# A change to a kernel

A Trainium2 kernel in raw Bass. Each change is traced through the code before it is run; then its result is given, and at the end why.

## The inputs

From the reference program:

~~~python
kernel_name = 'mk_xattn_ffn_d2_seqx_r8_8385d3'
~~~

The reference program's inputs, by name, type and shape:

~~~text
x: float32 [32, 128, 128]
ctx_1024: float32 [32, 128, 128]
L0_xattn_Wq1: float32 [16, 128, 8]
L0_xattn_bq1: float32 [16, 8]
L0_xattn_Wk1: float32 [16, 128, 8]
L0_xattn_bk1: float32 [16, 8]
L0_xattn_Wv1: float32 [16, 128, 8]
L0_xattn_bv1: float32 [16, 8]
L0_xattn_Wo1: float32 [128, 128]
L0_xattn_bo1: float32 [128]
L0_xattn_ln1_g: float32 [128]
L0_xattn_ln1_b: float32 [128]
L0_xattn_Wq2: float32 [16, 128, 8]
L0_xattn_bq2: float32 [16, 8]
L0_xattn_Wk2: float32 [16, 128, 8]
L0_xattn_bk2: float32 [16, 8]
L0_xattn_Wv2: float32 [16, 128, 8]
L0_xattn_bv2: float32 [16, 8]
L0_xattn_Wo2: float32 [128, 128]
L0_xattn_bo2: float32 [128]
L0_xattn_ln2_g: float32 [128]
L0_xattn_ln2_b: float32 [128]
L0_xattn_W_ff1: float32 [128, 256]
L0_xattn_b_ff1: float32 [256]
L0_xattn_W_ff2: float32 [256, 128]
L0_xattn_b_ff2: float32 [128]
L0_xattn_ln3_g: float32 [128]
L0_xattn_ln3_b: float32 [128]
L0_ffn_router_w: float32 [4, 128, 4]
L0_ffn_router_b: float32 [4, 4]
L0_ffn_ln_g: float32 [4, 4, 128]
L0_ffn_ln_b: float32 [4, 4, 128]
L0_ffn_w1: float32 [4, 4, 128, 512]
L0_ffn_b1: float32 [4, 4, 512]
L0_ffn_w2: float32 [4, 4, 512, 128]
L0_ffn_b2: float32 [4, 4, 128]
L1_xattn_Wk: float32 [128, 128]
L1_xattn_bk: float32 [128]
L1_xattn_Wq: float32 [128, 128]
L1_xattn_bq: float32 [128]
L1_xattn_Wv: float32 [128, 128]
L1_xattn_bv: float32 [128]
L1_xattn_Wo: float32 [128, 128]
L1_xattn_bo: float32 [128]
L1_ffn_gate_W: float32 [128, 8]
L1_ffn_W1: float32 [8, 128, 64]
L1_ffn_b1: float32 [8, 64]
L1_ffn_W2: float32 [8, 64, 128]
L1_ffn_b2: float32 [8, 128]
L1_ffn_Ws1: float32 [128, 64]
L1_ffn_bs1: float32 [64]
L1_ffn_Ws2: float32 [64, 128]
L1_ffn_bs2: float32 [128]
L1_ffn_route_scale: float32 []
~~~

## The kernel

This version passes the check below. Parts that the changes do not touch are left out, as marked.

~~~python
from contextlib import ExitStack
import numpy as np
import concourse.bass as bass
from concourse import mybir
F32 = mybir.dt.float32
F32R = mybir.dt.float32r
BF16 = mybir.dt.bfloat16
ALU = mybir.AluOpType
ACT = mybir.ActivationFunctionType
AX_X = mybir.AxisListType.X
P = 128
GB = 4
GT = GB * P
# ... lines 14 to 18 left out
C_ID, C_MQ, C_MK, C_ONE, C_HEAD = 0, P, 2 * P, 3 * P, 4 * P
# ... lines 20 to 22 left out
def Names(**things):
    return type("Names", (), things)
def some(value):
    return not isinstance(value, int) or value > 0
def held(eng, value):
    return value if isinstance(value, int) else eng.snap(value)
def group(t, g):
    return t[:, bass.ds(g * GB, GB), :]
def seq(t, g, b):
    return t[:, bass.ds(g * GB + b, 1), :]
def over_groups(eng, groups, body):
    body(0, 0, True, False)
    body(1, 1, False, False)
    with eng.Fori(0, (groups - 4) // 2) as i:
        body(2 * i + 2, 0, False, False)
        body(2 * i + 3, 1, False, False)
    body(groups - 2, 0, False, False)
    body(groups - 1, 1, False, True)
def ln_sems(sem, name):
    return Names(stats=sem(name + "_stats"), aggr=sem(name + "_aggr"), var=sem(name + "_var"),
                           root=sem(name + "_root"), norm=sem(name + "_norm"))
ROOT_STEPS = 11
MAGIC = float(0x5F3759DF)
def inverse_root(dve, s, n, t):
# ... lines 47 to 62 left out
def ln_stats(dve, s, src, t):
    for b in range(GB):
        ins = dve.bn_stats(t.st[:, b, :], src(b))
    ins.then_inc(s.stats, 1)
def ln_aggregate(dve, s, n, t):
# ... lines 68 to 80 left out
def ln_apply(dve, s, n, src, dst, t):
    dve.wait_ge(s.root, ROOT_STEPS * (n + 1))
    for b in range(GB):
        ins = dve.tensor_scalar(dst(b), src(b), t.mean[:, b:b + 1], t.rs[:, b:b + 1],
                                ALU.subtract, ALU.mult)
    ins.then_inc(s.norm, 1)
def ln_vector(dve, s, n, src, dst, t, wait_dst=None):
    ln_stats(dve, s, src, t)
    ln_aggregate(dve, s, n, t)
    inverse_root(dve, s, n, t)
    if wait_dst:
        wait_dst()
    ln_apply(dve, s, n, src, dst, t)
def diagonal(t, n, step, width):
    return bass.AP(tensor=t.tensor, offset=t.offset, ap=[list(t.ap[0]), [step, n], [1, width]])
def ln_tiles(sb, name):
    t = Names(st=sb(name + "_st", [P, GB, 6], F32), h=sb(name + "_h", [P, GB], mybir.dt.int32))
    t.sum, t.dif, t.dev, t.sq, t.mean, t.ve, t.v, t.y0, t.y1, t.y2, t.rs, t.a, t.b = (
# ... lines 99 to 105 stand in the diff
    U0 = G0 * UNITS
    S0 = G0 * GB
    C0 = (ph - 1) * NG
    LI0 = 0 if ph == 0 else NG
    SCALE = float(HD) ** -0.5
    R = HU * (HD + 1)
    with ExitStack() as ctx:
        def sb(name, shape, dt):
            return ctx.enter_context(nc.sbuf_tensor(f"{name}_{ph}", shape, dt))
# ... lines 115 to 134 left out
        OT = sb("OT", [P, GT], F32)
        Z = sb("Z", [P, GB, P], F32)
        Z2 = sb("Z2", [P, GB, P], F32)
# ... lines 138 to 143 stand in the diff
                eng.wait_ge(s.li.norm, LI0 + g + 1)
            else:
                eng.wait_ge(s.xs_ready, g + 1)
        def after_next(g):
            return not isinstance(g, int) or g + 2 < NG
# ... lines 149 to 152 left out
        block = ctx.enter_context(nc.Block())
        if cross:
            @block.sync
            def _(sp):
                def load(g, par, first, last):
                    if some(C0 + g - 1):
                        sp.wait_ge(s.c_transposed, C0 + g - 1)
                    sp.dma_start(CS[:, par, :, :], ctx_dram[bass.ds(g * GB, GB), :, :].rearrange(
                        "b s d -> s b d")).then_inc(s.c_loaded[par], 16)
                over_groups(sp, NG, load)
        @block.tensor
        def _(pe):
            def transpose_ctx(g, par):
                pe.wait_ge(s.c_loaded[par], 8 * (C0 + g - par) + 16)
                if some(G0 + g):
                    pe.wait_ge(s.v_ready, G0 + g)
                for b in range(GB):
                    ins = pe.transpose(MA[:, b * P:(b + 1) * P], CS[:, par, b, :], K.ident)
# ... lines 171 to 177 stand in the diff
                for b in range(GB):
                    ins = pe.transpose(MA[:, b * P:(b + 1) * P], XS[:, par, b, :], K.ident)
# ... lines 180 to 186 stand in the diff
                pe.wait_ge(s.q_ready, G0 + g + 1)
                pe.matmul(MA, W[:, 1, :], CT[:, par, :], start=True, stop=True).then_inc(s.k_done, 1)
# ... lines 189 to 208 left out
            def scores(g, par, u):
# ... lines 210 to 228 left out
            def weigh(g, par, u):
                b, half = u // 2, u % 2
                pe.wait_ge(s.exp_done, U0 + UNITS * g + u + 1)
                if half == 0:
                    pe.wait_ge(s.ve_ready, S0 + GB * g + b + 1)
                    if some(S0 + GB * g + b):
                        pe.wait_ge(s.on_ready, S0 + GB * g + b)
# ... lines 236 to 239 left out
            def turn_output(g, b):
                pe.wait_ge(s.os_ready, S0 + GB * g + b + 1)
                for half in range(2):
                    ins = pe.transpose(OB[:, 2 * P + half * R:2 * P + (half + 1) * R], OS[:, b % 2, half, :],
                                       K.ident[0:R, 0:R])
# ... lines 245 to 251 stand in the diff
                ins.then_inc(s.o_transposed, 1)
            def project_out(g):
                pe.wait_ge(s.ot_ready, G0 + g + 1)
                for b in range(GB):
# ... lines 256 to 261 stand in the diff
            project_q(0, 0, False)
            project_k(0, 0)
            project_v(0, 0)
            rounded_scores(0, 0, 0)
            def body(g, par, first, last):
                for u in range(UNITS):
# ... lines 268 to 280 left out
                        project_v(g + 1, 1 - par)
                    if u % 2 and (u >= 3 or not first):
# ... lines 283 to 291 stand in the diff
                        weigh(g - 1, 1 - par, UNITS - 1)
# ... lines 293 to 301 stand in the diff
                act.wait_ge(s.c_transposed, C0 + g + 1)
                if some(G0 + g - 1):
                    act.wait_ge(s.v_done, G0 + g - 1)
                act.activation(CT[:, par, :], MA, ACT.Copy).then_inc(s.ct_ready, 1)
            def xt_copy(g, par):
# ... lines 307 to 309 left out
                act.activation(XT[:, par, :], MA, ACT.Copy).then_inc(s.xt_ready, 1)
# ... lines 311 to 342 left out
            def os_copy(g, b):
# ... lines 344 to 347 left out
                act.activation(OS[:, b % 2, :, :], OB[0:R, 0:2 * P].rearrange("p (a q) -> p a q", a=2),
                               ACT.Copy).then_inc(s.os_ready, 1)
            def ot_copy(g):
                act.wait_ge(s.o_transposed, G0 + g + 1)
                if some(G0 + g):
                    act.wait_ge(s.z_done, G0 + g)
                act.activation(OT[:, :], MA, ACT.Copy).then_inc(s.ot_ready, 1)
            def exps(g, u):
                U = U0 + UNITS * g + u
                act.wait_ge(s.st_done, U + 1)
                if some(U - 1):
                    act.wait_ge(s.pv_done, U - 1)
# ... lines 360 to 365 stand in the diff
            xt_copy(0, 0)
            q_bias(0, 0)
# ... lines 368 to 370 left out
            def body(g, par, first, last):
                for u in range(UNITS):
# ... lines 373 to 376 left out
                    if u == 2 and not first:
                        ot_copy(g - 1)
                    if u == 4 and not last:
# ... lines 380 to 386 stand in the diff
                        os_copy(g - 1, GB - 1)
                    if u in (2, 4, 6):
                        os_copy(g, u // 2 - 1)
                    if u == 6 and not last:
                        q_heads(g + 1, 1 - par)
# ... lines 392 to 397 stand in the diff
                return lambda b: seq(X, g, b)
            def apply_input(g, par):
                if some(G0 + g - 1):
                    dve.wait_ge(s.x_transposed, G0 + g - 1)
                if ph == 0:
                    if some(g - 1):
                        dve.wait_ge(s.y_copied, g - 1)
                ln_apply(dve, s.li, LI0 + g, input_source(g), lambda b: XS[:, par, b:b + 1, :], tin)
            def values(g, par):
                dve.wait_ge(s.v_done, G0 + g + 1)
                if some(S0 + GB * (g - 1)):
                    dve.wait_ge(s.ve_ready, S0 + GB * (g - 1))
                dve.tensor_tensor(V[:, par, :, :], MA.rearrange("p (b d) -> p b d", b=GB),
                                  bv.unsqueeze(1).to_broadcast([P, GB, P]), ALU.add).then_inc(s.v_ready, 1)
# ... lines 412 to 418 left out
            def normalise(g, par, b):
# ... lines 420 to 424 left out
                if b == 0:
                    if some(G0 + g - 1):
                        dve.wait_ge(s.o_transposed, G0 + g - 1)
                dve.tensor_tensor(On[:, par, b, :].rearrange("p (h d) -> p h d", h=NH), o[:, :, 0:HD],
                                  rden[:, b % 2, :].unsqueeze(2).to_broadcast([P, NH, HD]),
                                  ALU.mult).then_inc(s.on_ready, 1)
            def read_output(g):
                dve.wait_ge(s.z_done, G0 + g + 1)
                if not norm_out:
                    if some(g):
# ... lines 435 to 447 stand in the diff
                ln_apply(dve, s.lo, G0 + g, lambda b: Z2[:, b, :], lambda b: Z3[:, b, :], tout)
            dve.memset(Kb[:, :, :, :].rearrange("p a r t -> p (a r t)"), 0.0).then_inc(s.zeroed, 1)
            if norm_in:
                for g in range(2):
                    ln_stats(dve, s.li, input_source(g), tin)
# ... lines 453 to 457 left out
            def body(g, par, first, last):
                for u in range(UNITS):
# ... lines 460 to 466 left out
                    if norm_in and after_next(g):
                        if u == 0:
                            ln_stats(dve, s.li, input_source(g + 2), tin)
                            ln_aggregate(dve, s.li, LI0 + g + 2, tin)
                        if u == 1:
                            inverse_root(dve, s.li, LI0 + g + 2, tin)
# ... lines 473 to 495 stand in the diff
                if ph == 1:
                    if some(G0 + g - 1):
                        pool.wait_ge(s.x_transposed, G0 + g - 1)
                    pool.tensor_copy(XS[:, par, :, :], group(Y, g)).then_inc(s.xs_ready, 1)
                if ph == 0:
                    pool.wait_ge(s.li.norm, LI0 + g + 1)
                    pool.tensor_copy(group(Y, g), XS[:, par, :, :]).then_inc(s.y_copied, 1)
            def spread(g, par, b):
                n = S0 + GB * g + b
                pool.wait_ge(s.v_ready, G0 + g + 1)
# ... lines 506 to 508 left out
                for half in range(2):
                    out = diagonal(ve[:, half, :], HU, R + HD + 1, HD)
# ... lines 511 to 523 stand in the diff
                    pool.tensor_tensor(group(Y, g), Z4[:, :, :], shift.unsqueeze(1).to_broadcast([P, GB, P]),
                                       ALU.add).then_inc(s.y_written, 1)
                else:
                    when = held(pool, G0 + g + 1)
                    pool.wait_ge(s.passed, 1)
                    pool.wait_ge(s.z_read, when)
                    pool.tensor_tensor(group(X, g), Z[:, :, :], group(X, g), ALU.add).then_inc(s.z_added, 1)
            pool.memset(Qb[:, :, :, :].rearrange("p a r t -> p (a r t)"), 0.0).then_inc(s.zeroed, 1)
            pool.memset(VE[:, :, :, :, :].rearrange("p a b h c -> p (a b h c)"), 0.0).then_inc(s.zeroed, 1)
            pool.wait_ge(s.zeroed, 3 * (ph + 1))
# ... lines 534 to 540 left out
            def body(g, par, first, last):
                spread(g, par, 1)
# ... lines 543 to 549 stand in the diff
                spread(g, par, 3)
# ... lines 551 to 664 stand in the diff
    le = L[:, :, :].unsqueeze(3).to_broadcast([P, GB, E, E])
    dve.tensor_tensor(T.gt[:, :, :, :], lj, le, ALU.is_gt).then_inc(s.select, 1)
    dve.tensor_tensor(T.ge[:, :, :, :], lj, le, ALU.is_ge).then_inc(s.select, 1)
    dve.wait_ge(s.select, k + 2)
    dve.tensor_tensor(T.ge2[:, :, :, :], T.ge[:, :, :, :],
                      tri.rearrange("p (o e j) -> p o e j", o=1, e=E).to_broadcast([P, GB, E, E]),
                      ALU.mult).then_inc(s.select, 1)
    dve.wait_ge(s.select, k + 3)
    dve.tensor_tensor(T.beat[:, :, :, :], T.gt[:, :, :, :], T.ge2[:, :, :, :], ALU.max).then_inc(s.select, 1)
    dve.wait_ge(s.select, k + 4)
    dve.tensor_reduce(T.rank[:, :, :], T.beat[:, :, :, :], AX_X, ALU.add).then_inc(s.select, 1)
    dve.wait_ge(s.select, k + 5)
    dve.tensor_scalar(T.sel[:, :, :], T.rank[:, :, :], 1.5, None, ALU.is_lt).then_inc(s.select, 1)
    dve.wait_ge(s.select, k + 6)
def select_tiles(sb, E):
    t = Names()
    t.gt, t.ge, t.ge2, t.beat = (sb(f"sel_{x}", [P, GB, E, E], F32) for x in ("gt", "ge", "ge2", "beat"))
    t.rank, t.sel = sb("sel_rank", [P, GB, E], F32), sb("sel_sel", [P, GB, E], F32)
    return t
def experts(nc, ps, s, NG, X, Y, D, K):
    NL, E, FC = D.NL, D.E, D.FC
    F = FC * P
    with ExitStack() as ctx:
        def sb(name, shape, dt):
            return ctx.enter_context(nc.sbuf_tensor("moe_" + name, shape, dt))
# ... lines 690 to 701 left out
        muS, muSb = sb("muS", [P, GB, E], F32), sb("muSb", [P, GB, E], F32)
# ... lines 703 to 709 stand in the diff
            for l in range(NL):
                over_groups(eng, NG, lambda g, par, first, last: body(l, g, par, last))
# ... lines 712 to 728 left out
        def _(pe):
# ... lines 730 to 747 left out
            def up(l, g, par, e):
# ... lines 749 to 761 left out
            def down(l, g, e):
                k = E * (NG * l + g) + e
                if some(k - 1):
                    pe.wait_ge(s.combined, k - 1)
                pe.wait_ge(s.gelu_done, FC * (k + 1))
                for b in range(GB):
                    for c in range(FC):
                        ins = pe.matmul(YB[:, e % 2, b * P:(b + 1) * P], HT[:, e % 2, c, b * P:(b + 1) * P],
                                        D.w2[:, l, e, c, :], start=c == 0, stop=c == FC - 1)
                ins.then_inc(s.y_done, 1)
# ... lines 772 to 781 left out
            def body(l, g, par, last):
                nxt = following(l, g, last)
                for e in range(E):
                    if e + 1 < E:
                        up(l, g, par, e + 1)
                    elif nxt:
                        up(*nxt, 1 - par, 0)
                    down(l, g, e)
                    if e == 0 and nxt:
                        transposes(*nxt, 1 - par)
                    if e == 1 and nxt:
                        router(*nxt, 1 - par)
            layers(pe, body)
        @block.scalar
        def _(act):
# ... lines 797 to 822 left out
            def body(l, g, par, last):
                nxt = following(l, g, last)
                for e in range(E):
                    if e + 1 < E:
                        gelu(l, g, e + 1)
                    elif nxt:
                        gelu(*nxt, 0)
                    if e == 0 and nxt:
                        high(*nxt, 1 - par)
                    if e == 2 and nxt:
                        tanh(*nxt)
            layers(act, body)
        @block.vector
# ... lines 836 to 848 stand in the diff
                if some(FC * E * (n - 1)):
# ... lines 850 to 852 left out
            def gates(l, g, par):
# ... lines 854 to 858 left out
                dve.tensor_tensor(Ls[:, :, :], RB[:, 0:GB * E].rearrange("p (b e) -> p b e", b=GB),
                                  sd[:, :].unsqueeze(2).to_broadcast([P, GB, E]), ALU.mult).then_inc(s.r_read, 1)
                dve.wait_ge(s.r_read, n + 1)
                dve.wait_ge(s.mu_ready, n + 1)
                dve.tensor_tensor(L[:, :, :], Ls[:, :, :], muSb[:, :, :], ALU.add).then_inc(s.logits, 1)
# ... lines 864 to 872 left out
            def gates_end(l, g, par):
# ... lines 874 to 883 left out
                dve.tensor_reduce(SG[:, par, :], G[:, par, :, :], AX_X, ALU.add).then_inc(s.gsum_ready, 1)
            def combine(l, g, par, e):
# ... lines 886 to 893 left out
                for b in range(GB):
                    ins = dve.scalar_tensor_tensor(
                        out=seq(Y, g, b) if e == E - 1 else ACC[:, par, b:b + 1, :],
# ... lines 897 to 908 stand in the diff
                nxt = following(l, g, last)
                for e in range(E):
                    if e == 0 and nxt:
                        norm(*nxt, 1 - par)
# ... lines 913 to 915 left out
                    if e == 1 and nxt:
# ... lines 917 to 922 stand in the diff
            def norm(l, g):
                n = NG * l + g
                pool.wait_ge(s.ln.root, ROOT_STEPS * (n + 1))
                if some(n):
                    pool.wait_ge(s.r_read, n)
                pool.tensor_tensor(sd[:, :], tl.v[:, :], tl.rs[:, :], ALU.mult).then_inc(s.sd_ready, 1)
# ... lines 929 to 940 left out
            def begin(l, g, par):
                n = NG * l + g
                pool.wait_ge(s.gsum_ready, n + 1)
                when = held(pool, E * (n - 1))
# ... lines 945 to 959 left out
            def add_to_stream(g):
                when = held(pool, E * ((NL - 1) * NG + g + 1))
# ... lines 962 to 980 left out
def last_experts(nc, ps, s, NG, X, D, K, out):
    E, H = D.E, D.H
    C = E * H // P
    HW = (C + 1) * P
    with ExitStack() as ctx:
        def sb(name, shape, dt):
            return ctx.enter_context(nc.sbuf_tensor("last_" + name, shape, dt))
# ... lines 988 to 996 left out
        sm, rsm = sb("sm", [P, GB], F32), sb("rsm", [P, GB], F32)
        XB = sb("XB", [P, 2, GB, P], F32)
        O = sb("O", [P, 2, GB, P], F32)
        tl, T = ln_tiles(sb, "t"), select_tiles(sb, E)
# ... lines 1001 to 1003 left out
        block = ctx.enter_context(nc.Block())
        @block.sync
        def _(sp):
            def body(g, par, first, last):
                sp.wait_ge(s.o_ready, g + 1)
                sp.dma_start(out[bass.ds(g * GB, GB), :, :].rearrange("b s d -> s b d"), O[:, par, :, :])\
                  .then_inc(s.stored[par], 16)
            over_groups(sp, NG, body)
            sp.wait_ge(s.stored[0], 16 * (NG // 2))
            sp.wait_ge(s.stored[1], 16 * (NG // 2))
        @block.tensor
        def _(pe):
# ... lines 1016 to 1031 left out
            def up(g, par):
# ... lines 1033 to 1056 left out
            def down(g, par):
# ... lines 1058 to 1074 left out
            def body(g, par, first, last):
                spread_gates(g, par)
                if not last:
                    up(g + 1, 1 - par)
                down(g, par)
                if after_next(g):
                    start(g + 2, par)
                if not last:
                    transpose_gates(g + 1)
                if after_next(g):
                    router(g + 2, par)
            over_groups(pe, NG, body)
        @block.scalar
        def _(act):
# ... lines 1089 to 1126 left out
            def body(g, par, first, last):
                if not last:
                    gelu(g + 1, 1 - par)
                if after_next(g):
                    high(g + 2, par)
                if not last:
                    gates(g + 1, 1 - par)
                if after_next(g):
                    expo(g + 2)
            over_groups(act, NG, body)
        @block.vector
        def _(dve):
            def norm(g, par):
                def free():
                    if some(g - 1):
                        dve.wait_ge(s.x_transposed, g - 1)
# ... lines 1143 to 1205 left out
            def body(g, par, first, last):
                apply(g, par)
                if after_next(g):
                    norm(g + 2, par)
                if not last:
                    gates(g + 1)
                result(g, par)
                if after_next(g):
                    low(g + 2, par)
                if not last:
                    split_gates(g + 1, 1 - par)
            over_groups(dve, NG, body)
        @block.gpsimd
        def _(pool):
            def body(g, par, first, last):
                when = held(pool, g - 1)
                pool.wait_ge(s.passed, 1)
                if some(when):
                    pool.wait_ge(s.o_ready, when)
                pool.tensor_tensor(XB[:, par, :, :], group(X, g), D.bs2.unsqueeze(1).to_broadcast([P, GB, P]),
                                   ALU.add).then_inc(s.xb_ready, 1)
# ... lines 1227 to 1234 stand in the diff
LAST_SEMS = ("w_high w_split x_transposed xh_ready xl_ready r_done ex_ready ex_read sig_ready score_ready select "
             "ss_ready sm_ready rsm_ready gate_ready g_transposed gt_ready gl_ready g_spread gated h_done gelu_done "
             "y_done xb_ready o_ready")
ROWS = ["bv0", "bo0", "bv1", "bo1", "bv2", "bo2", "g1", "s1", "g2", "s2", "g3", "s3", "b_ff2", "bs2"]
COLS = [("bq", 3), ("bk", 3), ("b_ff1", 2), ("scale", 1)]
def build(nc, A, dims):
    NB, NL, E0, FC0, E1, H1 = dims
    NG = NB // GB
    with ExitStack() as ctx:
        def sb(name, shape, dt=F32):
            return ctx.enter_context(nc.sbuf_tensor(name, shape, dt))
        def sem(name):
            return ctx.enter_context(nc.semaphore(name))
        def sems(prefix, names):
            return Names(**{n: sem(prefix + n) for n in names.split()})
        X, Y = sb("X", [P, NB, P]), sb("Y", [P, NB, P])
# ... lines 1251 to 1255 left out
        wf1, wf2 = sb("wf1", [P, 2 * P]), sb("wf2", [P, 2, P])
        mrw, mrb = sb("mrw", [P, NL, E0]), sb("mrb", [P, NL * E0])
        mcol = sb("mcol", [P, (2 + FC0) * NL * E0])
        lw1, lw2, lws2 = sb("lw1", [P, E1 * H1 + P]), sb("lw2", [P, E1 * H1 // P, P]), sb("lws2", [P, P])
        lgw, lb1, lb2 = sb("lgw", [P, E1]), sb("lb1", [P, E1 * H1 // P + 1]), sb("lb2", [P, P])
# ... lines 1261 to 1276 stand in the diff
        for n, k in COLS:
            col[n] = cols[:, at:at + k]
            at += k
        NE = NL * E0
        K = Names(
            ident=const[:, C_ID:C_ID + P], ones=const[:, C_ONE:C_ONE + P], head=const[:, C_HEAD:C_HEAD + 4],
# ... lines 1283 to 1287 left out
        with nc.Block() as block:
            @block.sync
            def _(sp):
                loads = [(const, A.const), (X, A.x.rearrange("b s d -> s b d")), (wa, A.wa), (rows, A.rows),
                         (cols, A.cols), (wf1, A.wf1), (wf2, A.wf2)]
                for dst, src in loads:
                    sp.dma_start(dst[:], src).then_inc(early, 16)
                for dst, src in small:
                    sp.dma_start(dst[:], src).then_inc(later, 16)
            @block.vector
            def _(dve):
                dve.wait_ge(early, 16 * 7)
                dve.tensor_copy(cb[:, :], const[:, 0:3 * P]).then_inc(cast, 1)
                dve.wait_ge(cast, 1)
# ... lines 1302 to 1308 stand in the diff
                mw1, mw2, mb2 = (large.enter_context(nc.sbuf_tensor(n, list(w.shape), F32))
                                 for n, w in (("mw1", A.mw1), ("mw2", A.mw2), ("mb2", A.mb2)))
                with nc.Block() as block:
                    @block.sync
# ... lines 1313 to 1322 stand in the diff
                    shift=mcol[:, NE:2 * NE], b1=mcol[:, 2 * NE:], b2=mb2), K)
        last_experts(nc, ps, sl, NG, X, Names(
            E=E1, H=H1, w1=lw1[:, :], w2=lw2, ws2=lws2[:, :], gw=lgw[:, :], b1=lb1, b2=lb2[:, :],
            bs2=row["bs2"], scale=col["scale"], spread=const[:, C_END:]), K, A.out)
# ... lines 1327 to 1338 left out
def kernel(**inputs):
    import concourse.bacc as _bacc
    from concourse.bass_utils import run_bass_kernel_spmd as _run
    I = {k: np.asarray(v) for k, v in inputs.items()}
    x = I["x"]
    NB = x.shape[0]
    NL, E0, _, F0 = I["L0_ffn_w1"].shape
    FC0 = F0 // P
    E1, _, H1 = I["L1_ffn_W1"].shape
# ... lines 1348 to 1384 left out
    A = Names(**{k: nc.dram_tensor(k + "_d", v.shape, F32, kind="ExternalInput").ap()
                           for k, v in arrays.items()})
    A.out = nc.dram_tensor("out_d", x.shape, F32, kind="ExternalOutput").ap()
# ... lines 1388 to 1390 left out
~~~

## The check

Each version is built for the chip and then run in the instruction-level simulator with its race detector on. The run must end, and the outputs must be finite and agree with the reference within bounds. A version can fail by a data race, a semaphore race, a deadlock, NaN or inf, wrong values, a read of memory that it has not written, or a refusal by the build. The simulator fills memory that was never written with NaN and refuses most reads of bytes that still belong to an earlier tile.

## Change 1, to the kernel above

~~~diff
--- before.py
+++ after.py
@@ -99,7 +99,7 @@
         sb(f"{name}_{x}", [P, GB], F32)
         for x in ("sum", "dif", "dev", "sq", "mean", "ve", "v", "y0", "y1", "y2", "rs", "a", "b"))
     return t
-def attention(nc, ps, s, ph, NG, X, Y, W, bq, bk, bv, bo, gain, shift, ctx_dram, K, causal):
+def attention(nc, ps, s, ph, NG, X, Y, W, bq, bk, bv, bo, gain, shift, ctx_dram, K, causal, ff=None):
     cross = ctx_dram is not None
     norm_in, norm_out = ph != 1, ph != 2
     G0 = ph * NG
@@ -138,6 +138,12 @@
         Z3 = sb("Z3", [P, GB, P], F32)
         Z4 = sb("Z4", [P, GB, P], F32)
         tin, tout = ln_tiles(sb, "ti"), ln_tiles(sb, "to")
+        if ff:
+            YS = sb("YS", [P, 2, GB, P], F32)
+            YT = sb("YT", [P, GT], F32)
+            RT = sb("RT", [P, 2, GT], F32)
+            F, F2, F3, F4, F5 = (sb(n, [P, GB, P], F32) for n in ("F", "F2", "F3", "F4", "F5"))
+            tff = ln_tiles(sb, "tf")
         SA, ST, MA, OB = ps[:, 0:2, :], ps[:, 2:6, :], ps[:, 6, :], ps[:, 7, :]
         def wait_source(eng, g):
             if norm_in:
@@ -171,7 +177,9 @@
                 ins.then_inc(s.c_transposed, 1)
             def transpose_x(g, par):
                 wait_source(pe, g)
-                if cross:
+                if ff and some(g - 2):
+                    pe.wait_ge(s.yt_ready, g - 2)
+                elif cross:
                     pe.wait_ge(s.ct_ready, C0 + g + 1)
                 elif some(G0 + g):
                     pe.wait_ge(s.v_ready, G0 + g)
@@ -180,7 +188,9 @@
                 ins.then_inc(s.x_transposed, 1)
             def project_q(g, par, after_out):
                 pe.wait_ge(s.xt_ready, G0 + g + 1)
-                if after_out:
+                if ff and some(g - 2):
+                    pe.wait_ge(s.f_read, g - 2)
+                elif after_out:
                     pe.wait_ge(s.z_read, G0 + g - 1)
                 pe.matmul(MA, W[:, 0, :], XT[:, par, :], start=True, stop=True).then_inc(s.q_done, 1)
             def project_k(g, par):
@@ -245,7 +255,9 @@
                 ins.then_inc(s.ob_turned, 1)
             def transpose_out(g, par, next_x):
                 pe.wait_ge(s.on_ready, GB * (G0 + g + 1))
-                if next_x:
+                if ff and some(g):
+                    pe.wait_ge(s.relu, 2 * g - 1)
+                elif next_x:
                     pe.wait_ge(s.xt_ready, G0 + g + 3)
                 for b in range(GB):
                     ins = pe.transpose(MA[:, b * P:(b + 1) * P], On[:, par, b, :], K.ident)
@@ -256,6 +268,23 @@
                     ins = pe.matmul(MA[:, b * P:(b + 1) * P], OT[:, b * P:(b + 1) * P], W[:, 3, :],
                                     start=True, stop=True)
                 ins.then_inc(s.z_done, 1)
+            def ff_turn(f, par, bank_read, count):
+                pe.wait_ge(s.ys_ready, f + 1)
+                pe.wait_ge(bank_read, count)
+                for b in range(GB):
+                    ins = pe.transpose(MA[:, b * P:(b + 1) * P], YS[:, par, b, :], K.ident)
+                ins.then_inc(s.y_turned, 1)
+            def ff_up(f, c, bank_read, count):
+                pe.wait_ge(s.yt_ready, f + 1)
+                pe.wait_ge(bank_read, count)
+                pe.matmul(MA, ff.w1[:, c * P:(c + 1) * P], YT[:, :], start=True, stop=True).then_inc(s.up, 1)
+            def ff_down(f):
+                pe.wait_ge(s.relu, 2 * f + 2)
+                for b in range(GB):
+                    for c in range(2):
+                        ins = pe.matmul(MA[:, b * P:(b + 1) * P], RT[:, c, b * P:(b + 1) * P], ff.w2[:, c, :],
+                                        start=c == 0, stop=c == 1)
+                ins.then_inc(s.down, 1)
             if cross:
                 transpose_ctx(0, 0)
             transpose_x(0, 0)
@@ -283,9 +312,24 @@
                         turn_output(*sequence_before(g, u))
                     if u == 2 and not first:
                         transpose_out(g - 1, 1 - par, not last)
-                    if u == 3 and not first:
+                    feed = ff and some(g - 1)
+                    if u == 3 and feed:
+                        ff_up(g - 2, 1, s.z_read, G0 + g)
+                    scores(g, par, u)
+                    if u == 0 and feed:
+                        if last:
+                            ff_turn(g - 2, par, s.v_ready, G0 + g + 1)
+                        else:
+                            ff_turn(g - 2, par, s.ct_ready, C0 + g + 2)
+                    if u == 1 and feed:
+                        if last:
+                            ff_up(g - 2, 0, s.yt_ready, g - 1)
+                        else:
+                            ff_up(g - 2, 0, s.xt_ready, G0 + g + 2)
+                    if u == 2 and not first:
                         project_out(g - 1)
-                    scores(g, par, u)
+                    if u == 3 and feed:
+                        ff_down(g - 2)
                     if u > 0:
                         weigh(g, par, u - 1)
                     elif not first:
@@ -293,9 +337,21 @@
             over_groups(pe, NG, body)
             weigh(NG - 1, 1, UNITS - 1)
             turn_output(NG - 1, GB - 1)
-            pe.wait_ge(s.z_read, G0 + NG - 1)
+            if ff:
+                pe.wait_ge(s.f_read, NG - 2)
+            else:
+                pe.wait_ge(s.z_read, G0 + NG - 1)
             transpose_out(NG - 1, 1, False)
             project_out(NG - 1)
+            if ff:
+                for f in (NG - 2, NG - 1):
+                    if f == NG - 2:
+                        ff_turn(f, f % 2, s.z_read, G0 + NG)
+                    else:
+                        ff_turn(f, f % 2, s.f_read, f)
+                    ff_up(f, 0, s.yt_ready, f + 1)
+                    ff_up(f, 1, s.relu, 2 * f + 1)
+                    ff_down(f)
         @block.scalar
         def _(act):
             def ct_copy(g, par):
@@ -360,6 +416,16 @@
                 act.activation(PT[:, u % 2, :, :].rearrange("p h q -> p (h q)"),
                                ST[:, 2 * (u % 2):2 * (u % 2) + 2, :].rearrange("p a n -> p (a n)"),
                                ACT.Exp, scale=SCALE).then_inc(s.exp_done, 1)
+            def yt_copy(f):
+                act.wait_ge(s.y_turned, f + 1)
+                if some(f):
+                    act.wait_ge(s.up, 2 * f)
+                act.activation(YT[:, :], MA, ACT.Copy).then_inc(s.yt_ready, 1)
+            def relu(f, c):
+                act.wait_ge(s.up, 2 * f + c + 1)
+                if some(f):
+                    act.wait_ge(s.down, f)
+                act.activation(RT[:, c, :], MA, ACT.Relu, bias=ff.b1[:, c:c + 1]).then_inc(s.relu, 1)
             act.wait_ge(s.zeroed, 3 * (ph + 1))
             if cross:
                 ct_copy(0, 0)
@@ -380,7 +446,14 @@
                         q_bias(g + 1, 1 - par)
                     if u == 5 and not last:
                         k_bias(g + 1, 1 - par)
+                    feed = ff and some(g - 1)
+                    if u == 3 and feed:
+                        relu(g - 2, 1)
                     exps(g, u)
+                    if u == 0 and feed:
+                        yt_copy(g - 2)
+                    if u == 1 and feed:
+                        relu(g - 2, 0)
                     if u == 5 and not last:
                         k_heads(g + 1, 1 - par)
                     if u == 0 and not first:
@@ -392,6 +465,11 @@
             over_groups(act, NG, body)
             os_copy(NG - 1, GB - 1)
             ot_copy(NG - 1)
+            if ff:
+                for f in (NG - 2, NG - 1):
+                    yt_copy(f)
+                    relu(f, 0)
+                    relu(f, 1)
         @block.vector
         def _(dve):
             def input_source(g):
@@ -435,13 +513,26 @@
                         dve.wait_ge(s.z_added, g)
                 dve.tensor_tensor(Z[:, :, :], MA.rearrange("p (b d) -> p b d", b=GB),
                                   bo.unsqueeze(1).to_broadcast([P, GB, P]), ALU.add).then_inc(s.z_read, 1)
-                if norm_out:
-                    if ph == 0:
-                        dve.wait_ge(s.y_copied, g + 1)
-                    dve.wait_ge(s.z_read, G0 + g + 1)
-                    dve.tensor_tensor(Z2[:, :, :], Z[:, :, :], group(Y, g), ALU.add).then_inc(s.z_summed, 1)
-                    dve.wait_ge(s.z_summed, G0 + g + 1)
-                    ln_stats(dve, s.lo, lambda b: Z2[:, b, :], tout)
+            def add_residual(g):
+                if ph == 0:
+                    dve.wait_ge(s.y_copied, g + 1)
+                dve.wait_ge(s.z_read, G0 + g + 1)
+                dve.tensor_tensor(Z2[:, :, :], Z[:, :, :], group(Y, g), ALU.add).then_inc(s.z_summed, 1)
+                dve.wait_ge(s.z_summed, G0 + g + 1)
+                ln_stats(dve, s.lo, lambda b: Z2[:, b, :], tout)
+            def ff_read(f):
+                dve.wait_ge(s.down, f + 1)
+                dve.tensor_tensor(F[:, :, :], MA.rearrange("p (b d) -> p b d", b=GB),
+                                  ff.b2.unsqueeze(1).to_broadcast([P, GB, P]), ALU.add).then_inc(s.f_read, 1)
+            def ff_residual(f, par):
+                dve.wait_ge(s.f_read, f + 1)
+                dve.tensor_tensor(F2[:, :, :], F[:, :, :], YS[:, par, :, :], ALU.add).then_inc(s.f_summed, 1)
+                dve.wait_ge(s.f_summed, f + 1)
+                ln_stats(dve, s.lf, lambda b: F2[:, b, :], tff)
+            def ff_apply(f):
+                if some(f):
+                    dve.wait_ge(s.f_scaled, f)
+                ln_apply(dve, s.lf, f, lambda b: F2[:, b, :], lambda b: F3[:, b, :], tff)
             def apply_output(g):
                 if some(G0 + g):
                     dve.wait_ge(s.z_scaled, G0 + g)
@@ -473,23 +564,43 @@
                         if u == 2:
                             apply_input(g + 2, par)
                     if not first:
+                        if u == 2:
+                            read_output(g - 1)
+                        if u == 3 and norm_out:
+                            add_residual(g - 1)
+                        if u == 4 and norm_out:
+                            ln_aggregate(dve, s.lo, G0 + g - 1, tout)
+                        if u == 5 and norm_out:
+                            inverse_root(dve, s.lo, G0 + g - 1, tout)
+                    if u == 6 and not last:
+                        values(g + 1, 1 - par)
+                    if u == 6 and norm_out and not first:
+                        apply_output(g - 1)
+                    if ff and some(g - 1):
                         if u == 3:
-                            read_output(g - 1)
-                        if u == 5 and norm_out:
-                            ln_aggregate(dve, s.lo, G0 + g - 1, tout)
-                        if u == 6 and norm_out:
-                            inverse_root(dve, s.lo, G0 + g - 1, tout)
-                        if u == 7 and norm_out:
-                            apply_output(g - 1)
-                    if u == 7 and not last:
-                        values(g + 1, 1 - par)
+                            ff_read(g - 2)
+                        if u == 4:
+                            ff_residual(g - 2, par)
+                        if u == 6:
+                            ln_aggregate(dve, s.lf, g - 2, tff)
+                        if u == 7:
+                            inverse_root(dve, s.lf, g - 2, tff)
+                            ff_apply(g - 2)
             over_groups(dve, NG, body)
             normalise(NG - 1, 1, GB - 1)
             read_output(NG - 1)
             if norm_out:
+                add_residual(NG - 1)
                 ln_aggregate(dve, s.lo, G0 + NG - 1, tout)
                 inverse_root(dve, s.lo, G0 + NG - 1, tout)
                 apply_output(NG - 1)
+            if ff:
+                for f in (NG - 2, NG - 1):
+                    ff_read(f)
+                    ff_residual(f, f % 2)
+                    ln_aggregate(dve, s.lf, f, tff)
+                    inverse_root(dve, s.lf, f, tff)
+                    ff_apply(f)
         @block.gpsimd
         def _(pool):
             def source(g, par):
@@ -511,13 +622,39 @@
                     ins = pool.tensor_tensor(out, V[:, par, b, half * 64:half * 64 + 64].rearrange(
                         "p (h d) -> p h d", h=HU), K.ones[:, 0:64].rearrange("p (h d) -> p h d", h=HU), ALU.mult)
                 ins.then_inc(s.ve_ready, 1)
-            def output(g):
+            def ff_output(f):
+                pool.wait_ge(s.lf.norm, f + 1)
+                if some(f):
+                    pool.wait_ge(s.f_shifted, f)
+                pool.tensor_tensor(F4[:, :, :], F3[:, :, :], ff.gain.unsqueeze(1).to_broadcast([P, GB, P]),
+                                   ALU.mult).then_inc(s.f_scaled, 1)
+                pool.wait_ge(s.f_scaled, f + 1)
+                if some(f):
+                    pool.wait_ge(s.f_added, f)
+                pool.tensor_tensor(F5[:, :, :], F4[:, :, :], ff.shift.unsqueeze(1).to_broadcast([P, GB, P]),
+                                   ALU.add).then_inc(s.f_shifted, 1)
+                when = held(pool, f + 1)
+                pool.wait_ge(s.passed, 1)
+                pool.wait_ge(s.f_shifted, when)
+                pool.tensor_tensor(group(X, f), F5[:, :, :], group(X, f), ALU.add).then_inc(s.f_added, 1)
+            def output(g, par):
                 if norm_out:
-                    if some(G0 + g):
+                    if ff:
+                        if some(g):
+                            pool.wait_ge(s.ys_ready, g)
+                    elif some(G0 + g):
                         pool.wait_ge(s.y_written, G0 + g)
                     pool.wait_ge(s.lo.norm, G0 + g + 1)
                     pool.tensor_tensor(Z4[:, :, :], Z3[:, :, :], gain.unsqueeze(1).to_broadcast([P, GB, P]),
                                        ALU.mult).then_inc(s.z_scaled, 1)
+                    if ff:
+                        pool.wait_ge(s.z_scaled, G0 + g + 1)
+                        if some(g - 1):
+                            pool.wait_ge(s.f_summed, g - 1)
+                        pool.tensor_tensor(YS[:, par, :, :], Z4[:, :, :],
+                                           shift.unsqueeze(1).to_broadcast([P, GB, P]), ALU.add)\
+                            .then_inc(s.ys_ready, 1)
+                        return
                     when = held(pool, G0 + g + 1)
                     pool.wait_ge(s.passed, 1)
                     pool.wait_ge(s.z_scaled, when)
@@ -543,7 +680,7 @@
                 if ph == 1 and after_next(g):
                     source(g + 2, par)
                 if not norm_out and not first:
-                    output(g - 1)
+                    output(g - 1, 1 - par)
                 spread(g, par, 2)
                 if ph == 0 and after_next(g):
                     source(g + 2, par)
@@ -551,114 +688,14 @@
                 if not last:
                     spread(g + 1, 1 - par, 0)
                 if norm_out and not first:
-                    output(g - 1)
+                    output(g - 1, 1 - par)
+                if ff and some(g - 1):
+                    ff_output(g - 2)
             over_groups(pool, NG, body)
-            output(NG - 1)
-def feed_forward(nc, ps, s, NG, X, Y, W1, W2, b1, b2, gain, shift, K):
-    with ExitStack() as ctx:
-        def sb(name, shape, dt):
-            return ctx.enter_context(nc.sbuf_tensor("ff_" + name, shape, dt))
-        YS = sb("YS", [P, 2, GB, P], F32)
-        YT = sb("YT", [P, 2, GT], F32)
-        RT = sb("RT", [P, 2, 2, GT], F32)
-        Z = sb("Z", [P, 2, GB, P], F32)
-        Z2 = sb("Z2", [P, 2, GB, P], F32)
-        Z3 = sb("Z3", [P, GB, P], F32)
-        Z4 = sb("Z4", [P, GB, P], F32)
-        Z5 = sb("Z5", [P, GB, P], F32)
-        t1, t2 = ln_tiles(sb, "t1"), ln_tiles(sb, "t2")
-        block = ctx.enter_context(nc.Block())
-        @block.tensor
-        def _(pe):
-            def up(g, par):
-                pe.wait_ge(s.ys, g + 1)
-                if some(g - 1):
-                    pe.wait_ge(s.yt, g - 1)
-                for b in range(GB):
-                    ins = pe.transpose(ps[:, par, b * P:(b + 1) * P], YS[:, par, b, :], K.ident)
-                ins.then_inc(s.yT, 1)
-                pe.wait_ge(s.yt, g + 1)
-                if some(g):
-                    pe.wait_ge(s.relu, g)
-                for c in range(2):
-                    ins = pe.matmul(ps[:, 2 + c, :], W1[:, c * P:(c + 1) * P], YT[:, par, :], start=True, stop=True)
-                ins.then_inc(s.up, 1)
-            def down(g, par):
-                pe.wait_ge(s.relu, g + 1)
-                if some(g - 1):
-                    pe.wait_ge(s.z, g - 1)
-                for b in range(GB):
-                    for c in range(2):
-                        ins = pe.matmul(ps[:, 4 + par, b * P:(b + 1) * P], RT[:, par, c, b * P:(b + 1) * P],
-                                        W2[:, c, :], start=c == 0, stop=c == 1)
-                ins.then_inc(s.down, 1)
-            def body(g, par, first, last):
-                if not last:
-                    up(g + 1, 1 - par)
-                down(g, par)
-            up(0, 0)
-            over_groups(pe, NG, body)
-        @block.scalar
-        def _(act):
-            def body(g, par, first, last):
-                act.wait_ge(s.yT, g + 1)
-                if some(g - 1):
-                    act.wait_ge(s.up, g - 1)
-                act.activation(YT[:, par, :], ps[:, par, :], ACT.Copy).then_inc(s.yt, 1)
-                act.wait_ge(s.up, g + 1)
-                if some(g - 1):
-                    act.wait_ge(s.down, g - 1)
-                for c in range(2):
-                    ins = act.activation(RT[:, par, c, :], ps[:, 2 + c, :], ACT.Relu, bias=b1[:, c:c + 1])
-                ins.then_inc(s.relu, 1)
-            over_groups(act, NG, body)
-        @block.vector
-        def _(dve):
-            def read(g, par):
-                dve.wait_ge(s.down, g + 1)
-                if some(g - 1):
-                    dve.wait_ge(s.zadd, g - 1)
-                dve.tensor_tensor(Z[:, par, :, :], ps[:, 4 + par, :].rearrange("p (b d) -> p b d", b=GB),
-                                  b2.unsqueeze(1).to_broadcast([P, GB, P]), ALU.add).then_inc(s.z, 1)
-            def body(g, par, first, last):
-                read(g, par)
-                dve.wait_ge(s.zadd, g + 1)
-                def free():
-                    if some(g):
-                        dve.wait_ge(s.zscale, g)
-                ln_vector(dve, s.l1, g, lambda b: Z2[:, par, b, :], lambda b: Z3[:, b, :], t1, free)
-                dve.wait_ge(s.xadd, g + 1)
-                ln_vector(dve, s.l2, g, lambda b: seq(X, g, b), lambda b: seq(Y, g, b), t2)
-            over_groups(dve, NG, body)
-        @block.gpsimd
-        def _(pool):
-            def stage(g, par):
-                if some(g - 1):
-                    pool.wait_ge(s.yT, g - 1)
-                pool.tensor_copy(YS[:, par, :, :], group(Y, g)).then_inc(s.ys, 1)
-            def body(g, par, first, last):
-                if not last:
-                    stage(g + 1, 1 - par)
-                when = held(pool, g + 1)
-                pool.wait_ge(s.passed, 1)
-                pool.wait_ge(s.z, when)
-                pool.tensor_tensor(Z2[:, par, :, :], Z[:, par, :, :], group(Y, g), ALU.add).then_inc(s.zadd, 1)
-                pool.wait_ge(s.l1.norm, g + 1)
-                if some(g):
-                    pool.wait_ge(s.zshift, g)
-                pool.tensor_tensor(Z4[:, :, :], Z3[:, :, :], gain.unsqueeze(1).to_broadcast([P, GB, P]),
-                                   ALU.mult).then_inc(s.zscale, 1)
-                pool.wait_ge(s.zscale, g + 1)
-                if some(g):
-                    pool.wait_ge(s.xadd, g)
-                pool.tensor_tensor(Z5[:, :, :], Z4[:, :, :], shift.unsqueeze(1).to_broadcast([P, GB, P]),
-                                   ALU.add).then_inc(s.zshift, 1)
-                when = held(pool, g + 1)
-                pool.wait_ge(s.passed, 1)
-                pool.wait_ge(s.zshift, when)
-                pool.tensor_tensor(group(X, g), Z5[:, :, :], group(X, g), ALU.add).then_inc(s.xadd, 1)
-            stage(0, 0)
-            over_groups(pool, NG, body)
+            output(NG - 1, 1)
+            if ff:
+                ff_output(NG - 2)
+                ff_output(NG - 1)
 def select_two(dve, s, n, E, L, T, tri):
     k = 6 * n
     lj = L[:, :, :].unsqueeze(2).to_broadcast([P, GB, E, E])
@@ -703,7 +740,7 @@
         Ls, L = sb("Ls", [P, GB, E], F32), sb("L", [P, GB, E], F32)
         SL, S2 = sb("SL", [P, GB, E], F32), sb("S2", [P, GB], F32)
         Dl, TH, HG = (sb(x, [P, GB, E], F32) for x in ("Dl", "TH", "HG"))
-        tl, T = ln_tiles(sb, "t"), select_tiles(sb, E)
+        tl, t0, T = ln_tiles(sb, "t"), ln_tiles(sb, "t0"), select_tiles(sb, E)
         HB, YB, TP, RB = ps[:, 0:4, :], ps[:, 4:6, :], ps[:, 6, :], ps[:, 7, :]
         block = ctx.enter_context(nc.Block())
         def layers(eng, body):
@@ -836,13 +873,17 @@
         def _(dve):
             def norm(l, g, par):
                 n = NG * l + g
-                if l:
+                if not l:
+                    dve.wait_ge(s.l0.norm, g + 1)
+                else:
                     if some(E * (n - NG + 1)):
                         dve.wait_ge(s.combined, E * (n - NG + 1))
                 def free():
                     if some(n - 1):
                         dve.wait_ge(s.x_transposed, n - 1)
                 ln_vector(dve, s.ln, n, lambda b: seq(Y, g, b), lambda b: XS[:, par, b:b + 1, :], tl, free)
+            def first_norm(g):
+                ln_vector(dve, s.l0, g, lambda b: seq(X, g, b), lambda b: seq(Y, g, b), t0)
             def low(l, g, par):
                 n = NG * l + g
                 dve.wait_ge(s.xh_ready, n + 1)
@@ -897,12 +938,14 @@
                         in0=YB[:, e % 2, b * P:(b + 1) * P].unsqueeze(1), scalar=G[:, par, b, e:e + 1],
                         in1=ACC[:, par, b:b + 1, :], op0=ALU.mult, op1=ALU.add)
                 ins.then_inc(s.combined, 1)
+            first_norm(0)
             prepare(dve, 0)
             dve.wait_ge(s.fold_done, 1)
             dve.tensor_tensor(B1[:, :], RB[:, 0:NL * E * FC], D.b1, ALU.add).then_inc(s.fold_read, 1)
             dve.tensor_copy(RS[:, :], TP[:, 0:NL * E]).then_inc(s.fold_read, 1)
             norm(0, 0, 0)
             low(0, 0, 0)
+            first_norm(1)
             gates(0, 0, 0)
             gates_end(0, 0, 0)
             def body(l, g, par, last):
@@ -917,6 +960,8 @@
                         gates(*nxt, 1 - par)
                     if e == 2 and nxt:
                         gates_end(*nxt, 1 - par)
+                    if e == 2 and l == 0 and (not isinstance(g, int) or g + 2 < NG):
+                        first_norm(g + 2)
             layers(dve, body)
         @block.gpsimd
         def _(pool):
@@ -1227,8 +1272,8 @@
             over_groups(pool, NG, body)
 ATT_SEMS = ("zeroed c_transposed ct_ready x_transposed xt_ready q_done q_ready qx_ready k_done k_ready kx_ready "
             "v_done v_ready ve_ready sa_done max_done st_done exp_done pv_done os_ready ob_turned rden_ready "
-            "on_ready o_transposed ot_ready z_done z_read z_summed z_added z_scaled y_written y_copied xs_ready")
-FF_SEMS = "ys yT yt up relu down z zadd zscale zshift xadd"
+            "on_ready o_transposed ot_ready z_done z_read z_summed z_added z_scaled y_written y_copied xs_ready "
+            "ys_ready y_turned yt_ready up relu down f_read f_summed f_scaled f_shifted f_added")
 MOE_SEMS = ("w_scaled w_high w_split fold_done fold_read x_transposed xh_ready xl_ready r_done r_read sd_ready "
             "mus_ready mu_ready logits select sel_logits sel_sum delta_ready th_ready th_read gate_ready "
             "gsum_ready acc_step b2_scaled combined h_done gelu_done y_done x_added")
@@ -1261,16 +1306,14 @@
         ps = ctx.enter_context(nc.psum_tensor("ps", [P, 8, 512], F32))
         early, later, cast = sem("early"), sem("later"), sem("cast")
         sa = sems("a_", ATT_SEMS)
-        sa.li, sa.lo = ln_sems(sem, "a_li"), ln_sems(sem, "a_lo")
+        sa.li, sa.lo, sa.lf = ln_sems(sem, "a_li"), ln_sems(sem, "a_lo"), ln_sems(sem, "a_lf")
         sa.c_loaded = [sem("a_c_loaded0"), sem("a_c_loaded1")]
-        sf = sems("f_", FF_SEMS)
-        sf.l1, sf.l2 = ln_sems(sem, "f_l1"), ln_sems(sem, "f_l2")
         sm = sems("m_", MOE_SEMS)
-        sm.ln = ln_sems(sem, "m_ln")
+        sm.ln, sm.l0 = ln_sems(sem, "m_ln"), ln_sems(sem, "m_l0")
         sl = sems("l_", LAST_SEMS)
         sl.ln = ln_sems(sem, "l_ln")
         sl.stored = [sem("l_stored0"), sem("l_stored1")]
-        for s in (sa, sa.li, sa.lo, sf, sf.l1, sf.l2, sm, sm.ln, sl, sl.ln):
+        for s in (sa, sa.li, sa.lo, sa.lf, sm, sm.ln, sm.l0, sl, sl.ln):
             s.passed = cast
         row = {n: rows[:, i, :] for i, n in enumerate(ROWS)}
         col, at = {}, 0
@@ -1302,7 +1345,9 @@
         for ph in range(3):
             attention(nc, ps, sa, ph, NG, X, Y, wa[:, ph, :, :], col["bq"][:, ph:ph + 1],
                       col["bk"][:, ph:ph + 1], row[f"bv{ph}"], row[f"bo{ph}"],
-                      row[f"g{ph + 1}"], row[f"s{ph + 1}"], A.ctx if ph else None, K, ph == 0)
+                      row[f"g{ph + 1}"], row[f"s{ph + 1}"], A.ctx if ph else None, K, ph == 0,
+                      Names(w1=wf1, w2=wf2, b1=col["b_ff1"], b2=row["b_ff2"], gain=row["g3"], shift=row["s3"])
+                      if ph == 1 else None)
             if ph != 1:
                 continue
             with ExitStack() as large:
@@ -1313,10 +1358,6 @@
                     def _(sp):
                         for dst, src in ((mw1, A.mw1), (mw2, A.mw2), (mb2, A.mb2)):
                             sp.dma_start(dst[:], src).then_inc(later, 16)
-                feed_forward(nc, ps, sf, NG, X, Y, wf1, wf2, col["b_ff1"], row["b_ff2"], row["g3"], row["s3"], K)
-                with nc.Block() as block:
-                    @block.sync
-                    def _(sp):
                         sp.wait_ge(later, 16 * (len(small) + 3))
                 experts(nc, ps, sm, NG, X, Y, Names(
                     NL=NL, E=E0, FC=FC0, w1=mw1, w2=mw2, rw=mrw[:, :, :], rb=mrb, gain=mcol[:, 0:NE],
~~~

### Trace

1. The diff in its order.
- `attention` gains `ff=None`. Phase 1 gets it as a `Names` object built from wf1, wf2, b_ff1, b_ff2, g3 and s3.
- New SBUF tensors under `if ff`: YS (two slots), YT, RT, F to F5 and the tff tiles.
- PE waits change in `transpose_x` (yt_ready), `project_q` (f_read) and `transpose_out` (relu).
- New PE functions `ff_turn`, `ff_up` and `ff_down` all write MA, which is PSUM bank 6.
- In the PE body, feed-forward steps go in at u = 0 to 3, and `project_out` follows `scores` at u = 2. The PE tail changes.
- ACT gains `yt_copy` and `relu`, in the body and in the tail.
- DVE splits `read_output`, adds `ff_read`, `ff_residual` and `ff_apply`, and shifts steps to earlier u.
- Pool gains `ff_output`; `output` takes `par` and writes YS when `ff` is set.
- `feed_forward` goes. `experts` gains t0 and `first_norm`, which turns X into Y. Semaphore names change, and the wait on `later` moves into the block with the loads.

2. Are the new names and operands legal? FF_SEMS held 11 names and ATT_SEMS gains 11; l1 and l2 give way to lf and l0, five semaphores each. The number of semaphores is unchanged. The `ff_up` output is 512 fp32 columns, which is one bank. `relu` reads PSUM and writes SBUF on ScalarE. `ff_read` has a single PSUM input, MA. Pool touches only SBUF: YS, Z4, F3, F4, F5 and X. Nothing here breaks a rule. About 20 KiB of data tiles are added in phase 1, but the total cannot be formed from the printed lines.

3. MA is one bank shared by everything, so its chain is traced for a middle trip, g = 4, in phase 1, with f = 2. The lines placing `transpose_ctx(g+1)` and `transpose_x(g+1)` are left out; the waits imply their places.
- u = 0: `ff_turn(2)` waits for `ct_ready` C0+6, the copy for group 5. `yt_copy(2)` raises yt_ready to 3.
- `transpose_x(5)` waits for `yt_ready` 3. `xt_copy(5)` brings xt_ready to G0+6, and `ff_up(2, 0)` waits for G0+6.
- `relu(2, 0)` brings relu to 2·2+1 = 5.
- u = 2: `transpose_out(3)` waits for `relu` 2·3-1 = 5. `ot_copy(3)` follows, then `project_out(3)`, and `read_output(3)` gives z_read G0+4.
- u = 3: `ff_up(2, 1)` waits for z_read G0+4. `relu(2, 1)` brings relu to 6. `ff_down(2)` waits for 6, and `ff_read(2)` gives f_read 3.
- `project_q(5)` waits for f_read 3.
Each MA writer follows the previous reader by an explicit wait, so bank 6 is ordered in the middle.

4. First trips. At g = 1, `some(0)` is False, so `feed` is off, and `transpose_out(0)` uses the `next_x` wait. `project_q(2)` has `some(0)` False and takes `z_read` G0+1, which `read_output(0)` provides in body 1. At g = 2, f = 0, `transpose_out(1)` waits for relu 1, which is `relu(0, 0)`. The start agrees.

5. The last body, g = NG-1, with f = NG-3. `ff_turn` waits for `v_ready` G0+NG, the value read of its own group, the last MA use. `ff_up(f, 0)` waits for yt_ready NG-2, which `yt_copy(NG-3)` meets. `transpose_out(NG-2)` waits for relu 2(NG-2)-1 = 2NG-5, and `relu(NG-3, 0)` brings it to 2(NG-3)+1 = 2NG-5. Then `relu(NG-3, 1)` brings 2NG-4, and `ff_read(NG-3)` brings f_read to NG-2. This trip completes.

6. The PE tail. After `pe.wait_ge(s.f_read, NG - 2)`, which is met, comes `transpose_out(NG - 1, 1, False)`. Is its inner wait met? The function tests `if ff and some(g): pe.wait_ge(s.relu, 2 * g - 1)`. Here g = NG-1 is a positive Python integer and `ff` is a plain object, hence true. The wait asks for 2(NG-1)-1 = 2NG-3.

7. How many relu increments exist then? `relu` adds one per call. In the ACT body it runs twice for each g from 2 to NG-1, so f = 0 to NG-3 gives 2(NG-2) = 2NG-4. With NG = 8 the wait asks for 13 and the count is 12. In the bodies the formula worked because `ff_up(g-2, 0)` for the same trip preceded `transpose_out(g-1)`; in the tail nothing of group NG-2 has been issued.

8. Could the missing increment come from elsewhere? The next is `relu(NG-2, 0)`, which waits for `s.up` at 2(NG-2)+1. That `up` comes from `ff_up(NG-2, 0)`, which stands on the PE queue behind `project_out(NG-1)`, hence behind the blocked wait. ACT is itself held earlier: `ot_copy(NG - 1)` waits for `o_transposed` G0+NG, which the blocked `transpose_out` would give. Phase 0 has `ff` None and adds nothing to `relu`; the experts use other semaphores. A wait in the PE stream holds everything after it. The LDWEIGHTS pull-ahead that the Trainium skill's TensorE page describes leaves matmuls in program order, so it gives no way around. The cycle is closed.

9. Slots of YS. Pool's `output(g-1, 1-par)` writes the slot of parity g-1 after `f_summed` g-2, the residual read of group g-3, which used that slot. That residual read comes after the `down` of g-3, hence after its `ff_turn`. Ordered.

10. F, F2 and F3. `ff_read(f+1)` rewrites F after the DVE stream has waited for `f_summed` f+1. F3 is rewritten after `f_scaled` f, Pool's read. F4 and F5 are guarded by `f_shifted` and `f_added`. F2 is rewritten at u = 4, after the DVE stream has waited for `f_read` f+1, which `ff_read` raises at u = 3, behind `ff_apply` of the previous trip. No value is lost here.

11. DVE now calls `values(g+1)` at u = 6 instead of u = 7. The line that places `project_v` is left out, so whether PE issues it early enough cannot be read off; a mismatch would also be a hang.

12. `y_written` is no longer raised in phase 1. Its wait in `output` stands in the non-ff branch of `norm_out`, which only phase 0 takes, with G0 = 0. Phase 2 has `norm_out` False. Counts hold.

13. `experts`: `first_norm(0)` raises l0.norm to 1 before `norm(0, 0)` waits for 1, and `first_norm(1)` precedes the body. `first_norm(g+2)` at e = 2 comes before the next trip's `norm(0, g+2)`. X is final after the attention block. No fault is found, and a run does not get this far.

14. Weighing: the fault in steps 6 to 8 is certain on every schedule. PE waits for relu 2NG-3 while only 2NG-4 can arrive. The traced MA and YS accesses before it are ordered, and no build rule is seen broken. The forecast is a hang at the end of phase 1.

Verdict before the run: it deadlocks (chance of passing: 3 in 100).

### Result

The version deadlocked.

~~~text
DeadlockException: Deadlock detected!
simulate(): machine quiescent with 42 timeline(s) still parked — deadlock:
  core 0 I-5413: parked on SemWait { wait: SyncWait { sync_type: semaphore, id: 140, ant_name: Some("a_relu"), wait_mode: sem_ge_imm, wait_value: Some(13), wait_reg: None }, receive_overhead_ns: 29 }
  core 0 I-6078: parked on SemWait { wait: SyncWait { sync_type: semaphore, id: 126, ant_name: Some("a_o_transposed"), wait_mode: sem_ge_imm, wait_value: Some(16), wait_reg: None }, receive_overhead_ns: 4 }
  core 0 I-7035: parked on SemWait { wait: SyncWait { sync_type: semaphore, id: 128, ant_name: Some("a_z_done"), wait_mode: sem_ge_imm, wait_value: Some(16), wait_reg: None }, receive_overhead_ns: 7 }
[cut]
~~~

## Trying a fix

Steps 6 to 8 of the trace found this fault. The `a_relu` wait for 13 is 2NG-3 with NG = 8; `a_o_transposed` 16 and `a_z_done` 16 are G0+NG in the ACT and DVE tails, held behind it. The rest of the message is cut.

~~~diff
--- before.py
+++ after.py
@@ -257,5 +257,6 @@
                 pe.wait_ge(s.on_ready, GB * (G0 + g + 1))
                 if ff and some(g):
-                    pe.wait_ge(s.relu, 2 * g - 1)
+                    if not isinstance(g, int) or g + 1 < NG:
+                        pe.wait_ge(s.relu, 2 * g - 1)
                 elif next_x:
                     pe.wait_ge(s.xt_ready, G0 + g + 3)
~~~

Only the tail call has integer g = NG-1, so it alone drops the relu wait. The preceding `f_read` NG-2 wait orders bank 6 after `ff_read(NG-3)`, its last reader. The last body's call, g = NG-2, keeps relu 2NG-5. The remaining tail counts agree on PE, ACT, DVE and Pool. The patch adds no space. The main risk is a hidden fault in phase 2 or in the left-out lines of `experts`, neither of which has run yet. Chance of passing: 86 in 100.

The patched version passed the check.

The run confirms that the tail wait was what blocked phase 1, and that the remaining phases and `experts` pass behind it; the patched version was not run on a chip. The patch cures the fault and gives up no overlap or part of the change, because the `f_read` wait before the call already orders bank 6. The relu wait could equally move to the body's call of `transpose_out`.

## Why change 1 failed

A queue cannot wait for an increment that depends on its own later instructions; the rule comes from the code. Before the change the tail's own `z_read` wait guarded bank 6, and `transpose_out` with `next_x` False added no wait but the one on `on_ready`, which is met. Inside the bodies the new formula holds, because `ff_up(g - 2, 0)` is issued before `transpose_out(g - 1)`. A chip would hang too, since the semaphore could not reach the count there either.

The trace in hindsight. The forecast of a deadlock was right, and steps 6 to 8 decided it.

Step 13 closed `norm(0, g+2)` on counts alone. The patched version keeps that plain wait on `l0.norm` and passes, so the simulator bears the step out.

Step 3 inferred the place of `transpose_x(5)` from the waits, because the lines that place it are left out. Step 11 left the place of `project_v` open. The patched version keeps both arrangements, and they pass in the simulator.

To carry over. When a wait's threshold is derived from the interleaving of a pipelined loop body, recount it at each call of the same helper outside the loop, against the increments that can arrive without any instruction that stands after the wait on the waiting queue.
